# A change to a kernel

A Trainium2 kernel in Tile. Each change is traced through the code before it is run; then its result is given, and at the end why.

## The inputs

From the reference program:

~~~python
kernel_name = 'mk_decoder_preln_d1_seqx_r4_e43b97'
~~~

The reference program's inputs, by name, type and shape:

~~~text
x: float32 [16, 112, 512]
ctx_2048: float32 [16, 375, 512]
mask_BxS2_ik0: int32 [16, 375]
L0_attn_Wq: float32 [512, 512]
L0_attn_Wk: float32 [512, 512]
L0_attn_Wv: float32 [512, 512]
L0_attn_Wo: float32 [512, 512]
L0_attn_Wdown: float32 [32, 32]
L0_attn_Wup: float32 [32, 32]
L0_xattn_Wq: float32 [512, 512]
L0_xattn_bq: float32 [512]
L0_xattn_Wk: float32 [512, 512]
L0_xattn_bk: float32 [512]
L0_xattn_Wv: float32 [512, 512]
L0_xattn_bv: float32 [512]
L0_xattn_Wo: float32 [512, 512]
L0_xattn_bo: float32 [512]
L0_xattn_ln_gamma: float32 [512]
L0_xattn_ln_beta: float32 [512]
L0_xattn_residual_scale: float32 []
L0_ffn_W1: float32 [2048, 512]
L0_ffn_W2: float32 [512, 2048]
L0_ffn_W3: float32 [2048, 512]
~~~

## The kernel

This version passes the check below.

~~~python
import math
from contextlib import ExitStack
import concourse.bass as bass
import concourse.tile as tile
from concourse import mybir
from concourse.bass import ds, ts
from concourse.masks import make_identity
from concourse._compat import with_exitstack
F32 = mybir.dt.float32
I32 = mybir.dt.int32
U8 = mybir.dt.uint8
AF = mybir.ActivationFunctionType
ALU = mybir.AluOpType
AX = mybir.AxisListType
P = 128
B, S, D = 16, 112, 512
S2 = 375
NT = B * S
TT = NT // P
C = D // P
H, DH = 16, 32
HG = 4
KC = 3
KP = S2 // KC
FF = 2048
FC = FF // P
GB = 4
GT = GB * S
NG = B // GB
EPS = 1e-5
LIM = 1e4
SCALE = 1.0 / math.sqrt(DH)
CLIP = 50.0 * math.sqrt(DH)
FB = 2 * P
@with_exitstack
def decoder_layer(
    ctx: ExitStack,
    tc: tile.TileContext,
    x: bass.AP,
    ctx_t: bass.AP,
    mask_t: bass.AP,
    a_wq: bass.AP,
    a_wk: bass.AP,
    a_wv: bass.AP,
    a_wo_t: bass.AP,
    a_down: bass.AP,
    a_up_t: bass.AP,
    c_wq_t: bass.AP,
    c_bq: bass.AP,
    c_wk_t: bass.AP,
    c_bk: bass.AP,
    c_wv_t: bass.AP,
    c_bv: bass.AP,
    c_wo_t: bass.AP,
    c_bo: bass.AP,
    c_gamma: bass.AP,
    c_beta: bass.AP,
    c_rs: bass.AP,
    f_w1_t: bass.AP,
    f_w2_t: bass.AP,
    f_w3_t: bass.AP,
    out: bass.AP,
):
    nc = tc.nc
    keep = ctx.enter_context(tc.tile_pool(name="keep", bufs=1))
    ps = ctx.enter_context(tc.tile_pool(name="ps", bufs=2, space=bass.MemoryType.PSUM))
    def psum(tag, bufs, shape):
        return ps.tile(shape, F32, tag=tag, bufs=bufs, name=tag)
    ident = keep.tile([P, P], F32, name="ident")
    make_identity(nc, ident)
    eps_t = keep.tile([P, 1], F32, name="eps_t")
    nc.gpsimd.memset(eps_t, EPS)
    ones = keep.tile([P, DH], F32, name="ones")
    nc.gpsimd.memset(ones, 1.0)
    xr = keep.tile([P, TT, D], F32, name="xr")
    xyT = keep.tile([P, C, NT], F32, name="xyT")
    for t in range(TT):
        nc.sync.dma_start(out=xr[:, t, :], in_=x[ts(t, P), :])
    both = ExitStack()
    lnp = both.enter_context(tc.tile_pool(name="lnp", bufs=2))
    def ln_stats(src, mv, k):
        st = lnp.tile([P, 6], F32, tag="st", name="st")
        nc.vector.bn_stats(st, src)
        nc.vector.bn_aggr(mv[:, k, :], st)
    def ln_rstd(mv, n):
        rstd = lnp.tile([P, TT], F32, tag="rstd", name="rstd")
        nc.scalar.activation(rstd[:, :n], mv[:, :n, 1], AF.Sqrt, bias=eps_t)
        nc.vector.reciprocal(rstd[:, :n], rstd[:, :n])
        return rstd
    def normalise(dst, src, mv, rstd, k):
        nc.vector.tensor_scalar(
            dst, src, mv[:, k, 0:1], rstd[:, k : k + 1], op0=ALU.subtract, op1=ALU.mult
        )
    def nan_clean(dst, src, fin):
        nc.gpsimd.tensor_scalar(dst, src, LIM, -LIM, op0=ALU.min, op1=ALU.max)
        nc.vector.tensor_scalar(fin, src, 0.0, 0.0, op0=ALU.mult, op1=ALU.is_equal)
        nc.vector.scalar_tensor_tensor(
            dst, in0=src, scalar=0.0, in1=dst, op0=ALU.max, op1=ALU.min
        )
        nc.vector.copy_predicated(dst, fin, src)
    def nan_clean_bounded(dst, src):
        nc.gpsimd.tensor_scalar(dst, src, LIM, -LIM, op0=ALU.min, op1=ALU.max)
        nc.vector.scalar_tensor_tensor(
            dst, in0=src, scalar=0.0, in1=dst, op0=ALU.max, op1=ALU.min
        )
    def to_features(src, t):
        tr = psum("mm", 2, [P, C, P])
        for c in range(C):
            nc.tensor.transpose(tr[:, c, :], src[:, ts(c, P)], ident)
        nc.scalar.copy(xyT[:, :, ts(t, P)], tr)
    def project_tokens(w, t):
        acc = psum("mm", 2, [P, D])
        for c in range(C):
            nc.tensor.matmul(
                acc, xyT[:, c, ts(t, P)], w[:, c, :], start=(c == 0), stop=(c == C - 1)
            )
        return acc
    def score_pair(rows):
        t = psum("sc", 2, [P, 2, 512])
        return t, t[:rows, :, : HG * S].rearrange("p i (j s) -> p i j s", j=HG)
    def weighted_values(y, sums, v, es, first, last):
        n = v.shape[0]
        for j in range(C):
            for i in range(HG):
                nc.tensor.matmul(
                    y[ts(i, DH), j, :],
                    v[:, HG * j + i, :],
                    es(i)[:, j, :],
                    start=first and j == 0,
                    stop=last,
                    skip_group_check=True,
                )
        for i in range(HG):
            nc.tensor.matmul(
                sums[ts(i, DH), :, :], ones[:n, :], es(i), start=first, stop=last
            )
    def store_features(y, sums, b, scale):
        r = lnp.tile([P, C, S], F32, tag="r", name="r", bufs=1)
        nc.vector.reciprocal(r, sums)
        nc.vector.scalar_tensor_tensor(
            xyT[:, :, ts(b, S)], in0=y, scalar=scale, in1=r, op0=ALU.mult, op1=ALU.mult
        )
    def whole_tiles(g):
        return range((g * GT) // P, ((g + 1) * GT) // P)
    xw = both.enter_context(tc.tile_pool(name="xw", bufs=1))
    w_xq = xw.tile([P, C, D], F32, name="w_xq")
    w_xk = xw.tile([P, C, D], F32, name="w_xk")
    w_xv = xw.tile([P, C, D], F32, name="w_xv")
    w_xo = xw.tile([P, C, D], F32, name="w_xo")
    with ExitStack() as scope:
        sw = scope.enter_context(tc.tile_pool(name="sw", bufs=1))
        wq = sw.tile([P, C, D], F32, name="wq")
        wk = sw.tile([P, C, D], F32, name="wk")
        wv = sw.tile([P, C, D], F32, name="wv")
        wo = sw.tile([P, C, D], F32, name="wo")
        bd_down = sw.tile([P, P], F32, name="bd_down")
        bd_up = sw.tile([P, P], F32, name="bd_up")
        nc.gpsimd.memset(bd_down, 0.0)
        nc.gpsimd.memset(bd_up, 0.0)
        for i in range(HG):
            nc.scalar.dma_start(out=bd_down[ts(i, DH), ts(i, DH)], in_=a_down)
            nc.scalar.dma_start(out=bd_up[ts(i, DH), ts(i, DH)], in_=a_up_t)
        with tc.tile_pool(name="raw", bufs=2) as raw:
            for src, dst in ((a_wq, wq), (a_wk, wk), (a_wv, wv), (a_wo_t, wo)):
                w = raw.tile([P, C, D], F32, tag="w", name="w")
                nc.scalar.dma_start(out=w, in_=src.rearrange("(c p) n -> p c n", p=P))
                for m in range(C):
                    acc = psum("mm", 2, [P, D])
                    if dst is wo:
                        nc.tensor.matmul(acc, bd_up, w[:, m, :], start=True, stop=True)
                    else:
                        for j in range(C):
                            nc.tensor.matmul(
                                acc[:, ts(j, P)],
                                w[:, j, ts(m, P)],
                                bd_down,
                                start=True,
                                stop=True,
                            )
                    nc.scalar.copy(dst[:, m, :], acc)
        for w, src in ((w_xk, c_wk_t), (w_xv, c_wv_t), (w_xq, c_wq_t), (w_xo, c_wo_t)):
            nc.sync.dma_start(out=w, in_=src.rearrange("(c p) n -> p c n", p=P))
        qk = scope.enter_context(tc.tile_pool(name="qk", bufs=2))
        att = scope.enter_context(tc.tile_pool(name="att", bufs=4))
        mv1 = lnp.tile([P, TT, 2], F32, tag="mv", name="mv1")
        for t in range(TT):
            ln_stats(xr[:, t, :], mv1, t)
        rstd1 = ln_rstd(mv1, TT)
        for t in range(TT):
            xn = lnp.tile([P, D], F32, tag="xn", name="xn")
            normalise(xn, xr[:, t, :], mv1, rstd1, t)
            to_features(xn, t)
        for g in range(NG):
            qT = qk.tile([P, C, GT], F32, tag="qT", name="qT")
            kT = qk.tile([P, C, GT], F32, tag="kT", name="kT")
            for w, dst in ((wq, qT), (wk, kT)):
                for j in range(C):
                    acc = psum("mm", 2, [P, D])
                    for c in range(C):
                        nc.tensor.matmul(
                            acc[:, :GT],
                            w[:, c, ts(j, P)],
                            xyT[:, c, ts(g, GT)],
                            start=(c == 0),
                            stop=(c == C - 1),
                        )
                    nc.scalar.copy(dst[:, j, :], acc[:, :GT])
            vs = []
            for bl in range(GB):
                b = g * GB + bl
                acc = psum("mm", 2, [P, D])
                for c in range(C):
                    nc.tensor.matmul(
                        acc[:S, :],
                        xyT[:, c, ts(b, S)],
                        wv[:, c, :],
                        start=(c == 0),
                        stop=(c == C - 1),
                    )
                v = att.tile([S, H, DH], F32, tag="v", name="v", bufs=5)
                nc.scalar.copy(v.rearrange("p h r -> p (h r)"), acc[:S, :])
                vs.append(v)
            for bl in range(GB):
                b = g * GB + bl
                scs = [score_pair(S) for _ in range(2)]
                for j in range(C):
                    for i in range(HG):
                        r = ds(i * DH, DH)
                        nc.tensor.matmul(
                            scs[i // 2][1][:, i % 2, j, :],
                            qT[r, j, ts(bl, S)],
                            kT[r, j, ts(bl, S)],
                            start=True,
                            stop=True,
                        )
                eTs = []
                for _, sc in scs:
                    mx = att.tile([S, 2, HG], F32, tag="mx", name="mx")
                    nc.vector.tensor_reduce(mx, sc, AX.X, ALU.max)
                    e = att.tile([S, 2, HG, S], F32, tag="e", name="e", bufs=3)
                    nc.vector.tensor_tensor(
                        e, sc, mx.unsqueeze(3).to_broadcast([S, 2, HG, S]), ALU.subtract
                    )
                    nc.scalar.activation(e, e, AF.Exp, scale=SCALE)
                    for i in range(2):
                        tr = psum("mm", 2, [P, C, P])
                        for j in range(C):
                            nc.tensor.transpose(tr[:S, j, :S], e[:, i, j, :], ident[:S, :S])
                        eT = att.tile([S, HG, S], F32, tag="eT", name="eT", bufs=8)
                        nc.scalar.copy(eT, tr[:S, :, :S])
                        eTs.append(eT)
                y = psum("ys", 2, [P, C, S])
                sums = psum("ys", 2, [P, C, S])
                weighted_values(y, sums, vs[bl], lambda i: eTs[i], True, True)
                store_features(y, sums, b, 1.0)
            tiles = whole_tiles(g)
            mv = lnp.tile([P, TT, 2], F32, tag="mv", name="mv2")
            for k, t in enumerate(tiles):
                acc = project_tokens(wo, t)
                nc.vector.tensor_tensor(xr[:, t, :], acc, xr[:, t, :], ALU.add)
                ln_stats(xr[:, t, :], mv, k)
            rstd = ln_rstd(mv, len(tiles))
            for k, t in enumerate(tiles):
                xn = lnp.tile([P, D], F32, tag="xn", name="xn")
                normalise(xn, xr[:, t, :], mv, rstd, k)
                hs = lnp.tile([P, D], F32, tag="hs", name="hs")
                nan_clean_bounded(hs, xn)
                to_features(hs, t)
    with ExitStack() as scope:
        xc = scope.enter_context(tc.tile_pool(name="xc", bufs=1))
        xp = scope.enter_context(tc.tile_pool(name="xp", bufs=2))
        bq = xc.tile([P, C], F32, name="bq")
        bk = xc.tile([P, C], F32, name="bk")
        nc.scalar.dma_start(out=bq, in_=c_bq)
        nc.scalar.dma_start(out=bk, in_=c_bk)
        rows = {}
        for name, src in (("bv", c_bv), ("bo", c_bo), ("gamma", c_gamma), ("beta", c_beta)):
            rows[name] = xc.tile([P, D], F32, name=name)
            nc.scalar.dma_start(out=rows[name], in_=src.partition_broadcast(P))
        rs = xc.tile([P, 1], F32, name="rs")
        nc.scalar.dma_start(out=rs, in_=c_rs.partition_broadcast(P))
        nc.vector.tensor_scalar(rs, rs, 0.0, 0.3, op0=ALU.max, op1=ALU.min)
        mi = xc.tile([KP, B * KC], I32, name="mi")
        nc.scalar.dma_start(out=mi, in_=mask_t)
        hi = xc.tile([KP, B * KC], F32, name="hi")
        nc.vector.tensor_scalar(hi, mi, 0.5, 2.0 * CLIP, op0=ALU.is_gt, op1=ALU.mult)
        nc.vector.tensor_scalar(hi, hi, -CLIP, None, op0=ALU.add)
        zero = xc.tile([KP, B * KC], F32, name="zero")
        nc.vector.tensor_scalar(zero, hi, 0.0, None, op0=ALU.min)
        def queries(g):
            qT = xp.tile([P, C, GT], F32, tag="qT", name="qT")
            for j in range(C):
                acc = psum("mm", 2, [P, D])
                for c in range(C):
                    nc.tensor.matmul(
                        acc[:, :GT],
                        w_xq[:, c, ts(j, P)],
                        xyT[:, c, ts(g, GT)],
                        start=(c == 0),
                        stop=(c == C - 1),
                    )
                raw = xp.tile([P, GT], F32, tag="qraw", name="raw")
                nc.scalar.activation(raw, acc[:, :GT], AF.Identity, bias=bq[:, j : j + 1])
                fin = xp.tile([P, GT], U8, tag="qfin", name="fin")
                nan_clean(qT[:, j, :], raw, fin)
            return qT
        def keys_values(b):
            craw = xp.tile([P, C, S2], F32, tag="craw", name="craw", bufs=1)
            nc.sync.dma_start(out=craw, in_=ctx_t[b])
            cT = xp.tile([P, C, S2], F32, tag="cT", name="cT")
            for half in range(2):
                fin = xp.tile([P, 2, S2], U8, tag="cfin", name="fin")
                nan_clean(cT[:, ts(half, 2), :], craw[:, ts(half, 2), :], fin)
            kT = xp.tile([P, C, S2], F32, tag="kT", name="kT")
            for half in range(2):
                raw = xp.tile([P, 2, S2], F32, tag="kraw", name="raw")
                for jj in range(2):
                    j = 2 * half + jj
                    acc = psum("mm", 2, [P, D])
                    for c in range(C):
                        nc.tensor.matmul(
                            acc[:, :S2],
                            w_xk[:, c, ts(j, P)],
                            cT[:, c, :],
                            start=(c == 0),
                            stop=(c == C - 1),
                        )
                    nc.scalar.activation(
                        raw[:, jj, :], acc[:, :S2], AF.Identity, bias=bk[:, j : j + 1]
                    )
                fin = xp.tile([P, 2, S2], U8, tag="cfin", name="fin")
                nan_clean(kT[:, ts(half, 2), :], raw, fin)
            v = xp.tile([KP, KC, H, DH], F32, tag="v", name="v")
            for kc in range(KC):
                acc = psum("mm", 2, [P, D])
                for c in range(C):
                    nc.tensor.matmul(
                        acc[:KP, :],
                        cT[:, c, ts(kc, KP)],
                        w_xv[:, c, :],
                        start=(c == 0),
                        stop=(c == C - 1),
                    )
                raw = xp.tile([KP, H, DH], F32, tag="vraw", name="raw")
                nc.vector.tensor_tensor(
                    raw.rearrange("p h r -> p (h r)"), acc[:KP, :], rows["bv"][:KP, :], ALU.add
                )
                fin = xp.tile([KP, H, DH], U8, tag="vfin", name="fin")
                nan_clean(v[:, kc, :, :], raw, fin)
            return kT, v
        def attend(b, qT, kT, v):
            bl = b % GB
            y = psum("ys", 2, [P, C, S])
            sums = psum("ys", 2, [P, C, S])
            for kc in range(KC):
                scs = [score_pair(KP) for _ in range(2)]
                for j in range(C):
                    for i in range(HG):
                        r = ds(i * DH, DH)
                        nc.tensor.matmul(
                            scs[i // 2][1][:, i % 2, j, :],
                            kT[r, j, ts(kc, KP)],
                            qT[r, j, ts(bl, S)],
                            start=True,
                            stop=True,
                        )
                k = b * KC + kc
                es = []
                for _, sc in scs:
                    e = xp.tile([KP, 2, HG, S], F32, tag="e", name="e", bufs=5)
                    nc.vector.tensor_scalar(
                        e, sc, -CLIP, hi[:, k : k + 1], op0=ALU.max, op1=ALU.min
                    )
                    nc.vector.scalar_tensor_tensor(
                        e, in0=sc, scalar=zero[:, k : k + 1], in1=e, op0=ALU.min, op1=ALU.max
                    )
                    nc.scalar.activation(e, e, AF.Exp, scale=SCALE)
                    es.append(e)
                weighted_values(
                    y, sums, v[:, kc, :, :], lambda i: es[i // 2][:, i % 2], kc == 0, kc == KC - 1
                )
            store_features(y, sums, b, 1.0 / (1.0 + 1e-8))
        ahead = keys_values(0)
        for g in range(NG):
            qT = queries(g)
            for b in range(g * GB, (g + 1) * GB):
                kT, v = ahead
                if b + 1 < B:
                    ahead = keys_values(b + 1)
                attend(b, qT, kT, v)
            tiles = whole_tiles(g)
            mvd = lnp.tile([P, TT, 2], F32, tag="mv", name="mvd")
            deltas = []
            for k, t in enumerate(tiles):
                acc = project_tokens(w_xo, t)
                raw = lnp.tile([P, D], F32, tag="xn", name="raw")
                nc.vector.tensor_tensor(raw, acc, rows["bo"], ALU.add)
                d = xp.tile([P, D], F32, tag="d", name="d", bufs=4)
                fin = lnp.tile([P, D], U8, tag="fin", name="fin")
                nan_clean(d, raw, fin)
                nc.vector.tensor_scalar(d, d, rs, None, op0=ALU.mult)
                ln_stats(d, mvd, k)
                deltas.append(d)
            rstd = ln_rstd(mvd, len(tiles))
            mv = lnp.tile([P, TT, 2], F32, tag="mv", name="mv3")
            for k, t in enumerate(tiles):
                d = deltas[k]
                normalise(d, d, mvd, rstd, k)
                nc.gpsimd.tensor_tensor(d, d, rows["gamma"], ALU.mult)
                nc.gpsimd.tensor_tensor(d, d, rows["beta"], ALU.add)
                nc.vector.tensor_tensor(xr[:, t, :], d, xr[:, t, :], ALU.add)
                ln_stats(xr[:, t, :], mv, k)
            rstd = ln_rstd(mv, len(tiles))
            for k, t in enumerate(tiles):
                xn = lnp.tile([P, D], F32, tag="hs", name="xn")
                normalise(xn, xr[:, t, :], mv, rstd, k)
                to_features(xn, t)
    both.close()
    fw = ctx.enter_context(tc.tile_pool(name="fw", bufs=1))
    w1 = fw.tile([P, C, FF], F32, name="w1")
    w3 = fw.tile([P, C, FF], F32, name="w3")
    w2 = fw.tile([P, FC, D], F32, name="w2")
    for q in range(4):
        for w, src in ((w1, f_w1_t), (w3, f_w3_t)):
            nc.sync.dma_start(
                out=w[:, :, ts(q, FF // 4)],
                in_=src[:, ts(q, FF // 4)].rearrange("(c p) f -> p c f", p=P),
            )
    hp = ctx.enter_context(tc.tile_pool(name="hp", bufs=2))
    with tc.tile_pool(name="had", bufs=2) as had:
        h_a = had.tile([P, P], F32, tag="h", name="h_a")
        nc.vector.tensor_copy(h_a, ident)
        n = 1
        while n < P:
            h_b = had.tile([P, P], F32, tag="h", name="h_b")
            a = h_a.rearrange("p (m two n) -> p m two n", two=2, n=n)
            o = h_b.rearrange("p (m two n) -> p m two n", two=2, n=n)
            nc.vector.tensor_tensor(o[:, :, 0, :], a[:, :, 0, :], a[:, :, 1, :], ALU.add)
            nc.vector.tensor_tensor(o[:, :, 1, :], a[:, :, 0, :], a[:, :, 1, :], ALU.subtract)
            h_a = h_b
            n *= 2
        for c in range(FC):
            raw = had.tile([P, D], F32, tag="raw", name="raw")
            nc.scalar.dma_start(out=raw, in_=f_w2_t[ts(c, P), :])
            acc = psum("mm", 2, [P, D])
            nc.tensor.matmul(acc, h_a, raw, start=True, stop=True)
            nc.scalar.activation(w2[:, c, :], acc, AF.Copy, scale=1.0 / math.sqrt(FF))
        n = 1
        while n < FC:
            for m in range(0, FC, 2 * n):
                for u in range(0, n, 2):
                    k = min(2, n)
                    a = w2[:, m + u : m + u + k, :]
                    b_ = w2[:, m + n + u : m + n + u + k, :]
                    diff = had.tile([P, 2, D], F32, tag="diff", name="diff")
                    nc.vector.tensor_tensor(diff[:, :k, :], a, b_, ALU.subtract)
                    nc.vector.tensor_tensor(a, a, b_, ALU.add)
                    nc.scalar.copy(b_, diff[:, :k, :])
            n *= 2
    for f in range(NT // FB):
        hT = hp.tile([P, FC, FB], F32, tag="hT", name="hT")
        for c in range(FC):
            up = psum("sc", 2, [P, 2, 512])
            for half, w in enumerate((w1, w3)):
                for k in range(C):
                    nc.tensor.matmul(
                        up[:, half, :FB],
                        w[:, k, ts(c, P)],
                        xyT[:, k, ts(f, FB)],
                        start=(k == 0),
                        stop=(k == C - 1),
                    )
            gate = hp.tile([P, FB], F32, tag="gate", name="gate")
            nc.scalar.activation(gate, up[:, 0, :FB], AF.Silu)
            nc.vector.tensor_tensor(hT[:, c, :], up[:, 1, :FB], gate, ALU.mult)
        for k in range(FB // P):
            t = f * (FB // P) + k
            acc = psum("mm", 2, [P, D])
            for c in range(FC):
                nc.tensor.matmul(
                    acc, hT[:, c, ts(k, P)], w2[:, c, :], start=(c == 0), stop=(c == FC - 1)
                )
            o = hp.tile([P, D], F32, tag="o", name="o")
            nc.vector.tensor_tensor(o, acc, xr[:, t, :], ALU.add)
            nc.sync.dma_start(out=out[ts(t, P), :], in_=o)
def kernel(**inputs):
    import numpy as np
    import concourse.bacc as bacc
    from concourse.bass_utils import run_bass_kernel_spmd
    a = {k: np.asarray(v) for k, v in inputs.items()}
    laid = {
        "x": a["x"].reshape(NT, D),
        "ctx": a["ctx_2048"].reshape(B, S2, C, P).transpose(0, 3, 2, 1),
        "mask": a["mask_BxS2_ik0"].reshape(B * KC, KP).T,
        "a_wq": a["L0_attn_Wq"],
        "a_wk": a["L0_attn_Wk"],
        "a_wv": a["L0_attn_Wv"],
        "a_wo": a["L0_attn_Wo"].T,
        "a_down": a["L0_attn_Wdown"],
        "a_up": a["L0_attn_Wup"].T,
        "c_wq": a["L0_xattn_Wq"].T,
        "c_bq": a["L0_xattn_bq"].reshape(C, P).T,
        "c_wk": a["L0_xattn_Wk"].T,
        "c_bk": a["L0_xattn_bk"].reshape(C, P).T,
        "c_wv": a["L0_xattn_Wv"].T,
        "c_bv": a["L0_xattn_bv"],
        "c_wo": a["L0_xattn_Wo"].T,
        "c_bo": a["L0_xattn_bo"],
        "c_gamma": a["L0_xattn_ln_gamma"],
        "c_beta": a["L0_xattn_ln_beta"],
        "c_rs": a["L0_xattn_residual_scale"].reshape(1),
        "f_w1": a["L0_ffn_W1"].T,
        "f_w2": a["L0_ffn_W2"].T,
        "f_w3": a["L0_ffn_W3"].T,
    }
    nc = bacc.Bacc("TRN2", target_bir_lowering=False, num_devices=1)
    arrays, args = {}, []
    for name, v in laid.items():
        v = np.ascontiguousarray(v)
        arrays[f"in_{name}"] = v
        args.append(
            nc.dram_tensor(
                f"in_{name}", v.shape, mybir.dt.from_np(v.dtype), kind="ExternalInput"
            ).ap()
        )
    args.append(nc.dram_tensor("out_y", (NT, D), F32, kind="ExternalOutput").ap())
    with tile.TileContext(nc) as tc:
        decoder_layer(tc, *args)
    r = run_bass_kernel_spmd(nc, [arrays], core_ids=[0])
    return r.results[0]["out_y"].reshape(B, S, D)
~~~

## The check

Each version is built for the chip and then run in the instruction-level simulator with its race detector on. The run must end, and the outputs must be finite and agree with the reference within bounds. A version can fail by a data race, a semaphore race, a deadlock, NaN or inf, wrong values, a read of memory that it has not written, or a refusal by the build. The simulator fills memory that was never written with NaN and refuses most reads of bytes that still belong to an earlier tile. Tile gives a tile its slot at its first write; tiles of one tag take their slots in the order in which the code first writes them, while other ready work may be reordered; a deadlock over slots is found when the kernel is built. The race detector takes semaphore waits and drains, with what follows from them, as order. Queue order serves between TensorE's matmuls and transposes, except in the row-tile case below; on another engine it does not order a compute instruction's write after an earlier compute instruction's read, whatever the distance. It also counts as data races, when nothing orders them, two engines on one PSUM bank and 32-partition quadrant, reads included; two matmuls from different row tiles of one tiling mode into one bank and quadrant; and two Pool instructions in which different Q7 cores both read or both write the same 16 partitions, the cores being counted from each operand's start partition. A wait on an engine's compute instruction covers its earlier compute instructions. Most reads of SBUF or PSUM bytes last written under another tensor's name are refused, padding included.

## Change 1, to the kernel above

~~~diff
--- before.py
+++ after.py
@@ -33,7 +33,7 @@
 CLIP = 50.0 * math.sqrt(DH)
 FB = 2 * P
 @with_exitstack
-def decoder_layer(
+def general_layer(
     ctx: ExitStack,
     tc: tile.TileContext,
     x: bass.AP,
@@ -483,6 +483,624 @@
             o = hp.tile([P, D], F32, tag="o", name="o")
             nc.vector.tensor_tensor(o, acc, xr[:, t, :], ALU.add)
             nc.sync.dma_start(out=out[ts(t, P), :], in_=o)
+class Filler:
+    def __init__(self):
+        self.queue = []
+        self.owed = 0.0
+    def add(self, *pieces):
+        self.queue.extend(pieces)
+    def fill(self, us):
+        self.owed += us
+        while self.queue and self.owed > 0:
+            took = next(self.queue[0], None)
+            if took is None:
+                self.queue.pop(0)
+            else:
+                self.owed -= took
+    def drain(self):
+        self.owed = 0.0
+        self.fill(1e9)
+        self.owed = 0.0
+@with_exitstack
+def finite_layer(
+    ctx: ExitStack,
+    tc: tile.TileContext,
+    unfit: bass.AP,
+    x: bass.AP,
+    ctx_t: bass.AP,
+    mask_t: bass.AP,
+    a_wq: bass.AP,
+    a_wk: bass.AP,
+    a_wv: bass.AP,
+    a_wo_t: bass.AP,
+    a_down: bass.AP,
+    a_up_t: bass.AP,
+    c_wq_t: bass.AP,
+    c_bq: bass.AP,
+    c_wk_t: bass.AP,
+    c_bk: bass.AP,
+    c_wv_t: bass.AP,
+    c_bv: bass.AP,
+    c_wo_t: bass.AP,
+    c_bo: bass.AP,
+    c_gamma: bass.AP,
+    c_beta: bass.AP,
+    c_rs: bass.AP,
+    f_w1_t: bass.AP,
+    f_w2_t: bass.AP,
+    f_w3_t: bass.AP,
+    out: bass.AP,
+):
+    nc = tc.nc
+    keep = ctx.enter_context(tc.tile_pool(name="keep", bufs=1))
+    ps = ctx.enter_context(tc.tile_pool(name="ps", bufs=2, space=bass.MemoryType.PSUM))
+    wt = ctx.enter_context(tc.tile_pool(name="wt", bufs=8))
+    ln = ctx.enter_context(tc.tile_pool(name="ln", bufs=2))
+    ev = ExitStack()
+    bigp = ev.enter_context(tc.tile_pool(name="bigp", bufs=6))
+    evp = ev.enter_context(tc.tile_pool(name="evp", bufs=4))
+    def psum(tag, shape):
+        return ps.tile(shape, F32, tag=tag, bufs=2, name=tag)
+    def weight(name):
+        return wt.tile([P, C, D], F32, tag="w", name=name)
+    def big(name):
+        return bigp.tile([P, C, GT], F32, tag="big", name=name)
+    def pair(name):
+        return evp.tile([P, 2, HG, S], F32, tag="e", name=name)
+    def values(name):
+        return evp.tile([P, H, DH], F32, tag="v", name=name, bufs=5)
+    def row(name):
+        return ln.tile([P, D], F32, tag="row", name=name, bufs=4)
+    raws = [weight(n) for n in ("raw_q", "raw_k", "raw_v")]
+    wq, wk, wv, wo = (weight(n) for n in ("wq", "wk", "wv", "wo"))
+    xk = weight("xk")
+    def load_weight(w, src):
+        nc.sync.dma_start(out=w, in_=src.rearrange("(c p) n -> p c n", p=P))
+    xr = keep.tile([P, TT, D], F32, name="xr")
+    def load_x(tiles):
+        for t in tiles:
+            nc.sync.dma_start(out=xr[:, t, :], in_=x[ts(t, P), :])
+    read = [range(0, 4), range(4, 7), range(7, 11), range(11, 14)]
+    whole = [range((g * GT) // P, ((g + 1) * GT) // P) for g in range(NG)]
+    bd_down = keep.tile([P, P], F32, name="bd_down")
+    bd_up = keep.tile([P, P], F32, name="bd_up")
+    nc.gpsimd.memset(bd_down, 0.0)
+    nc.gpsimd.memset(bd_up, 0.0)
+    for i in range(HG):
+        nc.scalar.dma_start(out=bd_down[ts(i, DH), ts(i, DH)], in_=a_down)
+    load_weight(raws[0], a_wq)
+    load_x(read[0])
+    load_weight(raws[1], a_wk)
+    load_weight(raws[2], a_wv)
+    for i in range(HG):
+        nc.scalar.dma_start(out=bd_up[ts(i, DH), ts(i, DH)], in_=a_up_t)
+    load_x(read[1])
+    load_weight(wo, a_wo_t)
+    load_x(read[2])
+    load_x(read[3])
+    load_weight(xk, c_wk_t)
+    ident = keep.tile([P, P], F32, name="ident")
+    make_identity(nc, ident)
+    eps_t = keep.tile([P, 1], F32, name="eps_t")
+    nc.gpsimd.memset(eps_t, EPS)
+    ones = keep.tile([P, P], F32, name="ones")
+    nc.gpsimd.memset(ones, 1.0)
+    xyT = keep.tile([P, C, NT], F32, name="xyT")
+    seen = keep.tile([P, 4 * TT * 2 + (B + NG) * C], F32, name="seen")
+    mv = seen[:, : 4 * TT * 2].rearrange("p (l t s) -> p l t s", l=4, s=2)
+    ssq = seen[:, 4 * TT * 2 :].rearrange("p (b j) -> p b j", j=C)
+    bq = keep.tile([P, C], F32, name="bq")
+    bk = keep.tile([P, C], F32, name="bk")
+    bv = keep.tile([P, C], F32, name="bv")
+    nc.gpsimd.dma_start(out=bq, in_=c_bq)
+    nc.gpsimd.dma_start(out=bk, in_=c_bk)
+    nc.gpsimd.dma_start(out=bv, in_=c_bv.rearrange("(c p) -> p c", p=P))
+    rows = {}
+    for name, src in (("bo", c_bo), ("gamma", c_gamma)):
+        rows[name] = keep.tile([P, D], F32, name=name)
+        nc.gpsimd.dma_start(out=rows[name], in_=src.partition_broadcast(P))
+    rs = keep.tile([P, 1], F32, name="rs")
+    nc.gpsimd.dma_start(out=rs, in_=c_rs.partition_broadcast(P))
+    nc.gpsimd.tensor_scalar(rs, rs, 0.0, 0.3, op0=ALU.max, op1=ALU.min)
+    rs2 = keep.tile([P, 1], F32, name="rs2")
+    nc.gpsimd.tensor_tensor(rs2, rs, rs, ALU.mult)
+    mi = keep.tile([KP, B * KC], I32, name="mi")
+    nc.gpsimd.dma_start(out=mi, in_=mask_t)
+    hi = keep.tile([KP, B * KC], F32, name="hi")
+    nc.gpsimd.tensor_scalar(hi, mi, 0.5, 2.0 * CLIP, op0=ALU.is_gt, op1=ALU.mult)
+    nc.gpsimd.tensor_scalar(hi, hi, -CLIP, None, op0=ALU.add)
+    def stats(src, l, t):
+        st = ln.tile([P, 6], F32, tag="st", name="st")
+        nc.vector.bn_stats(st, src)
+        nc.vector.bn_aggr(mv[:, l, t, :], st)
+    def rstd_of(l, tiles, scale=1.0):
+        rstd = ln.tile([P, TT], F32, tag="rstd", name="rstd", bufs=4)
+        r = rstd[:, : len(tiles)]
+        nc.scalar.activation(
+            r, mv[:, l, tiles[0] : tiles[-1] + 1, 1], AF.Sqrt, bias=eps_t, scale=scale
+        )
+        nc.vector.reciprocal(r, r)
+        return rstd
+    def normalised(l, tiles, rstd, k):
+        xn = row("xn")
+        t = tiles[k]
+        nc.vector.tensor_scalar(
+            xn,
+            xr[:, t, :],
+            mv[:, l, t, 0:1],
+            rstd[:, k : k + 1],
+            op0=ALU.subtract,
+            op1=ALU.mult,
+        )
+        return xn
+    class Norm:
+        def __init__(self, l, tiles):
+            self.l, self.tiles = l, tiles
+        def start(self, with_stats):
+            if with_stats:
+                for t in self.tiles:
+                    stats(xr[:, t, :], self.l, t)
+            self.rstd = rstd_of(self.l, self.tiles)
+            self.xn = [normalised(self.l, self.tiles, self.rstd, k) for k in range(2)]
+        def begin(self):
+            self.start(True)
+            yield 0.0
+        def transposes(self):
+            for k, t in enumerate(self.tiles):
+                tr = psum("mm", [P, C, P])
+                for c in range(C):
+                    nc.tensor.transpose(tr[:, c, :], self.xn[k][:, ts(c, P)], ident)
+                nc.scalar.copy(xyT[:, :, ts(t, P)], tr)
+                if k + 2 < len(self.tiles):
+                    self.xn.append(normalised(self.l, self.tiles, self.rstd, k + 2))
+                yield 0.5
+            if self.l == 1:
+                beta = row("beta")
+                nc.gpsimd.dma_start(out=beta, in_=c_beta.partition_broadcast(P))
+                for t in self.tiles:
+                    nc.gpsimd.tensor_tensor(xr[:, t, :], xr[:, t, :], beta, ALU.add)
+    def fold(dst, src, bd, turned):
+        for m in range(C):
+            acc = psum("mm", [P, D])
+            if turned:
+                for j in range(C):
+                    nc.tensor.matmul(
+                        acc[:, ts(j, P)], src[:, j, ts(m, P)], bd, start=True, stop=True
+                    )
+            else:
+                nc.tensor.matmul(acc, bd, src[:, m, :], start=True, stop=True)
+            nc.scalar.copy(dst[:, m, :], acc)
+            yield 0.9
+    def features(dst, w, src, n, bias=None):
+        for j in range(C):
+            acc = psum("mm", [P, D])
+            for c in range(C):
+                nc.tensor.matmul(
+                    acc[:, :n], w[:, c, ts(j, P)], src[:, c, :], start=(c == 0), stop=(c == C - 1)
+                )
+            if bias is None:
+                nc.scalar.copy(dst[:, j, :n], acc[:, :n])
+            else:
+                nc.scalar.activation(
+                    dst[:, j, :n], acc[:, :n], AF.Identity, bias=bias[:, j : j + 1]
+                )
+            yield n * 4 / 600.0
+    def squares(src, n, k):
+        for j in range(C):
+            junk = ln.tile([P, GT], F32, tag="r", name="junk")
+            nc.vector.tensor_tensor_reduce(
+                junk[:, :n],
+                src[:, j, :n],
+                src[:, j, :n],
+                1.0,
+                0.0,
+                ALU.mult,
+                ALU.add,
+                ssq[:, k, j : j + 1],
+            )
+    def token_rows(dst, w, src):
+        n = src.shape[2]
+        acc = psum("mm", [P, D])
+        for c in range(C):
+            nc.tensor.matmul(
+                acc[:n, :], src[:, c, :], w[:, c, :], start=(c == 0), stop=(c == C - 1)
+            )
+        nc.scalar.copy(dst[:n].rearrange("p h r -> p (h r)"), acc[:n, :])
+    def project(w, t):
+        acc = psum("mm", [P, D])
+        for c in range(C):
+            nc.tensor.matmul(
+                acc, xyT[:, c, ts(t, P)], w[:, c, :], start=(c == 0), stop=(c == C - 1)
+            )
+        return acc
+    def scores(k_of, q_of, rows_):
+        scs = [psum("sc", [P, 2, 512]) for _ in range(2)]
+        views = [
+            s[:rows_, :, : HG * S].rearrange("p i (j s) -> p i j s", j=HG) for s in scs
+        ]
+        for j in range(C):
+            for i in range(HG):
+                nc.tensor.matmul(
+                    views[i // 2][:, i % 2, j, :], k_of(i, j), q_of(i, j), start=True, stop=True
+                )
+        return views
+    def weighted_values(y, sums, v, es, first, last):
+        n = v.shape[0]
+        for j in range(C):
+            for i in range(HG):
+                nc.tensor.matmul(
+                    y[ts(i, DH), j, :],
+                    v[:, HG * j + i, :],
+                    es[i // 2][:n, i % 2, j, :],
+                    start=first and j == 0,
+                    stop=last,
+                    skip_group_check=True,
+                )
+        for i in range(HG):
+            nc.tensor.matmul(
+                sums[ts(i, DH), :, :], ones[:n, :DH], es[i // 2][:n, i % 2], start=first, stop=last
+            )
+    def store_features(y, sums, b, scale):
+        r = ln.tile([P, C, S], F32, tag="r", name="r")
+        nc.vector.reciprocal(r, sums)
+        nc.vector.scalar_tensor_tensor(
+            xyT[:, :, ts(b, S)], in0=y, scalar=scale, in1=r, op0=ALU.mult, op1=ALU.mult
+        )
+    class Group:
+        def __init__(self, g):
+            self.g, self.v = g, []
+        def queries(self):
+            self.q = big("qT")
+            yield from features(self.q, wq, xyT[:, :, ts(self.g, GT)], GT)
+        def keys(self):
+            self.k = big("kT")
+            yield from features(self.k, wk, xyT[:, :, ts(self.g, GT)], GT)
+        def values(self, bls):
+            for bl in bls:
+                v = values("v")
+                token_rows(v[:S], wv, xyT[:, :, ds(self.g * GT + bl * S, S)])
+                self.v.append(v)
+                yield 3.5
+    def after_self(tiles, norm):
+        for t in tiles:
+            acc = project(wo, t)
+            nc.vector.tensor_tensor(xr[:, t, :], acc, xr[:, t, :], ALU.add)
+            stats(xr[:, t, :], norm.l, t)
+            yield 3.5
+        norm.start(False)
+    def self_attention(b, grp, f, us):
+        bl = b % GB
+        scs = scores(
+            lambda i, j: grp.q[ds(i * DH, DH), j, ts(bl, S)],
+            lambda i, j: grp.k[ds(i * DH, DH), j, ts(bl, S)],
+            S,
+        )
+        es = []
+        for sc in scs:
+            mx = ln.tile([S, 2, HG], F32, tag="mx", name="mx")
+            nc.vector.reduce_max(mx, sc, axis=AX.X)
+            e = pair("e")[:S]
+            nc.vector.tensor_tensor(
+                e, sc, mx.unsqueeze(3).to_broadcast([S, 2, HG, S]), ALU.subtract
+            )
+            nc.scalar.activation(e, e, AF.Exp, scale=SCALE)
+            es.append(e)
+        f.fill(0.35 * us)
+        eTs = []
+        for e, share in zip(es, (0.2, 0.2)):
+            tr = psum("sc", [P, 2, 512])
+            trv = tr[:S, :, : HG * S].rearrange("p i (j s) -> p i j s", j=HG)
+            for i in range(2):
+                for j in range(C):
+                    nc.tensor.transpose(trv[:, i, j, :], e[:, i, j, :], ident[:S, :S])
+            eT = pair("eT")
+            nc.scalar.copy(eT[:S], trv)
+            eTs.append(eT)
+            f.fill(share * us)
+        y = psum("ys", [P, C, S])
+        sums = psum("ys", [P, C, S])
+        weighted_values(y, sums, grp.v[bl][:S], eTs, True, True)
+        store_features(y, sums, b, 1.0)
+        f.drain()
+    class Keys:
+        def __init__(self, b):
+            self.b, self.v = b, []
+            self.c = big("cT")
+            nc.sync.dma_start(out=self.c[:, :, :S2], in_=ctx_t[b])
+        def keys(self):
+            self.k = big("kT")
+            yield from features(self.k, xk, self.c[:, :, :S2], S2, bk)
+            squares(self.k, S2, self.b)
+        def values(self):
+            for kc in range(KC):
+                v = values("v")
+                token_rows(v[:KP], xv, self.c[:, :, ts(kc, KP)])
+                self.v.append(v)
+                yield 3.5
+    class Queries:
+        def __init__(self, g):
+            self.g = g
+        def pieces(self):
+            self.q = big("qT")
+            yield from features(self.q, xq, xyT[:, :, ts(self.g, GT)], GT, bq)
+            squares(self.q, GT, B + self.g)
+    def output_bias():
+        rep = row("rep")
+        repv = rep.rearrange("p (c m) -> p c m", c=C)
+        for c in range(C):
+            nc.gpsimd.tensor_scalar(repv[:, c, :], ones, bv[:, c : c + 1], None, op0=ALU.mult)
+        yield 0.0
+        acc = psum("mm", [P, D])
+        for c in range(C):
+            nc.tensor.matmul(
+                acc, repv[:, c, :], xo[:, c, :], start=(c == 0), stop=(c == C - 1)
+            )
+        nc.vector.tensor_tensor(rows["bo"], acc, rows["bo"], ALU.add)
+        yield 3.5
+    def after_cross(tiles, norm):
+        ds_ = []
+        for t in tiles:
+            acc = project(xo, t)
+            d = row("d")
+            nc.vector.tensor_tensor(d, acc, rows["bo"], ALU.add)
+            stats(d, 2, t)
+            ds_.append(d)
+            yield 3.5
+        rstd = rstd_of(2, tiles, rs2)
+        nc.vector.tensor_scalar(
+            rstd[:, : len(tiles)], rstd[:, : len(tiles)], rs, None, op0=ALU.mult
+        )
+        for k, t in enumerate(tiles):
+            d = ds_[k]
+            nc.vector.scalar_tensor_tensor(
+                d,
+                in0=d,
+                scalar=mv[:, 2, t, 0:1],
+                in1=rows["gamma"],
+                op0=ALU.subtract,
+                op1=ALU.mult,
+            )
+            nc.vector.scalar_tensor_tensor(
+                xr[:, t, :],
+                in0=d,
+                scalar=rstd[:, k : k + 1],
+                in1=xr[:, t, :],
+                op0=ALU.mult,
+                op1=ALU.add,
+            )
+            stats(xr[:, t, :], norm.l, t)
+        norm.start(False)
+    class Cross:
+        def __init__(self):
+            self.late = None
+        def step(self, b, kc, q, keys):
+            bl = b % GB
+            scs = scores(
+                lambda i, j: keys.k[ds(i * DH, DH), j, ts(kc, KP)],
+                lambda i, j: q[ds(i * DH, DH), j, ts(bl, S)],
+                KP,
+            )
+            n = b * KC + kc
+            es = []
+            for sc in scs:
+                e = pair("e")
+                nc.vector.tensor_scalar(
+                    e[:KP], sc, -CLIP, hi[:, n : n + 1], op0=ALU.max, op1=ALU.min
+                )
+                nc.scalar.activation(e[:KP], e[:KP], AF.Exp, scale=SCALE)
+                es.append(e)
+            self.finish()
+            self.late = (b, kc, keys.v[kc][:KP], es)
+        def finish(self):
+            if self.late is None:
+                return
+            b, kc, v, es = self.late
+            self.late = None
+            if kc == 0:
+                self.y = psum("ys", [P, C, S])
+                self.sums = psum("ys", [P, C, S])
+            weighted_values(self.y, self.sums, v, es, kc == 0, kc == KC - 1)
+            if kc == KC - 1:
+                store_features(self.y, self.sums, b, 1.0 / (1.0 + 1e-8))
+    class Hidden:
+        def __init__(self, f):
+            self.f, self.t = f, None
+        def pieces(self, chunks):
+            for c in chunks:
+                if self.t is None:
+                    self.t = fw.tile([P, FC, FB], F32, tag="hT", name="hT", bufs=2)
+                up = psum("sc", [P, 2, 512])
+                for half, w in enumerate((w1, w3)):
+                    for k in range(C):
+                        nc.tensor.matmul(
+                            up[:, half, :FB],
+                            w[c // C][:, k, ts(c % C, P)],
+                            xyT[:, k, ts(self.f, FB)],
+                            start=(k == 0),
+                            stop=(k == C - 1),
+                        )
+                gate = ln.tile([P, FB], F32, tag="r", name="gate")
+                nc.scalar.activation(gate, up[:, 0, :FB], AF.Silu)
+                nc.vector.tensor_tensor(self.t[:, c, :], up[:, 1, :FB], gate, ALU.mult)
+                yield 3.5
+    w1, w3 = [], []
+    def load_ffn(n):
+        for q in range(len(w1), n):
+            for ws, src in ((w1, f_w1_t), (w3, f_w3_t)):
+                w = weight("f")
+                load_weight(w, src[:, ts(q, D)])
+                ws.append(w)
+    pe = ctx.enter_context(tc.manual_schedule(engines={mybir.EngineType.PE}))
+    f = Filler()
+    n1 = [Norm(0, r) for r in read]
+    n2 = [Norm(1, r) for r in whole]
+    n3 = [Norm(3, r) for r in whole]
+    grp = [Group(g) for g in range(NG)]
+    n1[0].start(True)
+    f.add(fold(wq, raws[0], bd_down, True))
+    f.add(n1[0].transposes(), grp[0].queries())
+    f.add(fold(wk, raws[1], bd_down, True), grp[0].keys())
+    f.add(fold(wv, raws[2], bd_down, True), grp[0].values(range(GB)))
+    f.drain()
+    xv = weight("xv")
+    xq = weight("xq")
+    xo = weight("xo")
+    kv = []
+    qs = []
+    def lay(b, us, *pieces):
+        f.add(*pieces)
+        self_attention(b, grp[b // GB], f, us)
+    n1[1].start(True)
+    lay(0, 13, n1[1].transposes(), grp[1].queries())
+    lay(1, 12, grp[1].keys())
+    lay(2, 11, fold(wo, wo, bd_up, False), grp[1].values(range(2)))
+    load_weight(xv, c_wv_t)
+    load_weight(xq, c_wq_t)
+    load_weight(xo, c_wo_t)
+    n1[2].start(True)
+    lay(3, 9, n1[2].transposes(), grp[1].values(range(2, GB)))
+    lay(4, 10, after_self(whole[0], n2[0]))
+    lay(5, 12, grp[2].queries())
+    lay(6, 14, grp[2].keys(), n2[0].transposes())
+    n1[3].start(True)
+    lay(7, 16, n1[3].transposes(), grp[2].values(range(GB)))
+    lay(8, 14, after_self(whole[1], n2[1]))
+    lay(9, 12, grp[3].queries())
+    lay(10, 14, grp[3].keys(), n2[1].transposes())
+    lay(11, 14, grp[3].values(range(GB)))
+    kv.append(Keys(0))
+    lay(12, 14, after_self(whole[2], n2[2]), output_bias())
+    lay(13, 12, kv[0].keys(), n2[2].transposes())
+    lay(14, 11, kv[0].values())
+    kv.append(Keys(1))
+    qs.append(Queries(0))
+    lay(15, 12, qs[0].pieces())
+    load_ffn(2)
+    cross = Cross()
+    n3w = None
+    hidden = [Hidden(n) for n in range(NT // FB)]
+    for b in range(B):
+        g, bl = divmod(b, GB)
+        us = 0.0
+        if b + 2 < B:
+            kv.append(Keys(b + 2))
+        if b + 1 < B:
+            f.add(kv[b + 1].keys())
+            us += 20.5
+        if bl == 0:
+            if g == 0:
+                f.add(after_self(whole[3], n2[3]))
+            elif g < 3:
+                f.add(after_cross(whole[g - 1], n3[g - 1]))
+            us += 13.0 if g < 3 else 0.0
+        if b + 1 < B:
+            f.add(kv[b + 1].values())
+        if bl == 2:
+            if g < 3:
+                f.add(n2[3].transposes() if g == 0 else n3[g - 1].transposes())
+                us += 2.0
+            if g + 1 < NG:
+                qs.append(Queries(g + 1))
+                f.add(qs[g + 1].pieces())
+                us += 12.0
+        if b == B - 1:
+            f.add(after_cross(whole[2], n3[2]))
+            us += 10.5
+        for kc in range(KC):
+            cross.step(b, kc, qs[g].q, kv[b])
+            f.fill(us / KC)
+        f.drain()
+    cross.finish()
+    ev.close()
+    fw = ctx.enter_context(tc.tile_pool(name="fw", bufs=1, reuse_waits="tile"))
+    w2 = fw.tile([P, FC, D], F32, name="w2")
+    def hadamard():
+        h_a = ident
+        n = 1
+        while n < P:
+            h_b = keep.tile([P, P], F32, name=f"h{n}") if n == P // 2 else (bd_up, bd_down)[
+                (n.bit_length()) % 2
+            ]
+            a = h_a.rearrange("p (m two n) -> p m two n", two=2, n=n)
+            o = h_b.rearrange("p (m two n) -> p m two n", two=2, n=n)
+            nc.vector.tensor_tensor(o[:, :, 0, :], a[:, :, 0, :], a[:, :, 1, :], ALU.add)
+            nc.vector.tensor_tensor(o[:, :, 1, :], a[:, :, 0, :], a[:, :, 1, :], ALU.subtract)
+            h_a = h_b
+            n *= 2
+        for c in range(FC):
+            raw = row("raw")
+            nc.scalar.dma_start(out=raw, in_=f_w2_t[ts(c, P), :])
+            acc = psum("mm", [P, D])
+            nc.tensor.matmul(acc, h_a, raw, start=True, stop=True)
+            nc.scalar.activation(w2[:, c, :], acc, AF.Copy, scale=1.0 / math.sqrt(FF))
+            yield 0.9
+        n = 1
+        while n < FC:
+            for m in range(0, FC, 2 * n):
+                for u in range(n):
+                    a = w2[:, m + u, :]
+                    b_ = w2[:, m + n + u, :]
+                    diff = row("diff")
+                    nc.vector.tensor_tensor(diff, a, b_, ALU.subtract)
+                    nc.vector.tensor_tensor(a, a, b_, ALU.add)
+                    nc.scalar.copy(b_, diff)
+            n *= 2
+    def output(blk):
+        for k in range(FB // P):
+            t = blk.f * (FB // P) + k
+            acc = psum("mm", [P, D])
+            for c in range(FC):
+                nc.tensor.matmul(
+                    acc,
+                    blk.t[:, c, ts(k, P)],
+                    w2[:, c, :],
+                    start=(c == 0),
+                    stop=(c == FC - 1),
+                )
+            o = row("o")
+            nc.vector.tensor_tensor(o, acc, xr[:, t, :], ALU.add)
+            nc.sync.dma_start(out=out[ts(t, P), :], in_=o)
+            yield 13.7
+    load_ffn(4)
+    had = hadamard()
+    for piece in (
+        hidden[0].pieces(range(4)),
+        n3[2].transposes(),
+        after_cross(whole[3], n3[3]),
+        hidden[0].pieces(range(4, FC)),
+        n3[3].transposes(),
+        hidden[1].pieces(range(4)),
+    ):
+        for _ in piece:
+            pass
+    for c in range(4, FC):
+        next(had, None)
+        next(had, None)
+        for _ in hidden[1].pieces([c]):
+            pass
+    for _ in had:
+        pass
+    good = ln.tile([P, seen.shape[1]], F32, tag="good", name="good", bufs=1)
+    nc.vector.tensor_scalar(good, seen, 0.0, 0.0, op0=ALU.mult, op1=ALU.is_equal)
+    count = ln.tile([P, 1], F32, tag="count", name="count", bufs=1)
+    nc.vector.tensor_reduce(count, good, axis=AX.X, op=ALU.min)
+    total = psum("ys", [P, C, S])
+    nc.tensor.matmul(total[:1, 0, :1], count, ones[:, :1], start=True, stop=True)
+    nc.vector.tensor_scalar(unfit, total[:1, 0, :1], P - 0.5, None, op0=ALU.is_lt)
+    for blk in range(NT // FB):
+        for _ in output(hidden[blk]):
+            pass
+        if blk + 2 < NT // FB:
+            for _ in hidden[blk + 2].pieces(range(FC)):
+                pass
+@with_exitstack
+def decoder_layer(ctx: ExitStack, tc: tile.TileContext, *args):
+    nc = tc.nc
+    flag = ctx.enter_context(tc.tile_pool(name="flag", bufs=1))
+    unfit = flag.tile([1, 1], I32, name="unfit")
+    finite_layer(tc, unfit, *args)
+    with tc.If(nc.values_load(unfit, min_val=0, max_val=1, skip_runtime_bounds_check_because="a comparison gives 0 or 1") > 0):
+        general_layer(tc, *args)
 def kernel(**inputs):
     import numpy as np
     import concourse.bacc as bacc
~~~

### Trace

1. The diff, in order.
   - The old function becomes `general_layer`, body unchanged.
   - `Filler` only orders emission of generators.
   - `finite_layer` is new. Pools: `keep`, `ps` (mm 2, sc 2, ys 2), `wt` (8), `ln`, `bigp` (6), `evp` (e 4, v 5), later `fw`. PE is put under `manual_schedule`.
   - The new `decoder_layer` holds `unfit` [1,1] I32 and puts `general_layer` under `tc.If`.

2. SBUF space, padded to 32 bytes per partition.
   - `keep`: xr and xyT 57344; bd_down, bd_up, ident, ones and h64 2560; seen 768; bo and gamma 4096; six small tiles 192; mi and hi 384. Total 65344.
   - `wt`: 8 x 8192 = 65536.
   - `ln`: row 8192, r 3584, good 768, st 64, rstd 256, mx 64, count 32. Total 12960.
   - `bigp` 6 x 7168 = 43008; `evp` 14336 + 10240. Together 67584.
   - With `flag` 32 the sum is 211456 against about 212,800, so about 1,350 bytes remain. After `ev.close()`, `fw` takes 32768 + 2 x 16384 = 65536, under the 67584 freed.
   - `general_layer` peaks in its cross scope at about 102208 + 108736 = 210944, plus 32. It fits, since `finite_layer` has closed its pools by then.
   - PSUM is 2 + 4 + 2 = 8 banks in each.

3. Are the `xyT` columns overwritten too early?
   - `whole` is 0-2, 3-6, 7-9, 10-13; `read` is 0-3, 4-6, 7-10, 11-13.
   - Group 0 (columns 0-447) has q, k and v before `lay(0`. Group 1 gets q in lay 0, k in lay 1, v in lays 2 and 3, before lay 4 stores column 448 onward. Groups 2 and 3 finish values in lays 7 and 11.
   - `after_self(whole[0]` in lay 4 reads columns 0-383 after b=0..3. `n2[0].transposes()` overwrites them in lay 6. Tile 3 (384-511) belongs to `whole[1]`, projected in lay 8 after b=7.
   - `Queries(0)` in lay 15 needs tile 3 normalised, which lay 10 does. `Queries(2)` at b=6 needs tile 10, which b=2 does.
   - `after_cross(whole[0]` at b=4 needs b=3 stored; `self.finish()` inside step (4, 0) precedes `f.fill`. The last group follows `cross.finish()`. The order holds.

4. Could the `v` tag, five slots with PE fixed, lock up?
   - Self: v5 in lay 2 needs v0 (b=0), v7 in lay 3 needs v2, v11 in lay 7 needs v6, v15 in lay 11 needs v10. All were read earlier on PE.
   - Cross: the third value tile for b+1 needs (b, kc=0), read when step kc=1 calls `finish`. At b=0 the share is 33.5/3 = 11.2: after kc=0 four keys and one projection, after kc=1 three projections, after kc=2 the values. At b=1 the share is 6.83: three keys; one key and two values; the third value after kc=2. At b=2 it is 11.5: after kc=0 four keys and one value; the third value comes after kc=1. No value tile is early.

5. The `big` tag, six slots.
   - At b=2 the live set is qs0, cT3, kT2, cT4, kT3 and then qs1: exactly six. At b=3 it is qs0, qs1, cT4, kT3, cT5 and kT4, with cT3 and kT2 finished: six again.
   - Strict rotation would hand kT3 the slot of qs0, still needed at b=3, and PE could not advance. Slots come from a free pool, so kT3 takes a finished one such as cT2 or kT1. No cycle.

6. The `w` tag, eight slots.
   - raw x3, wq, wk, wv, wo, xk fill it; xv, xq and xo take the raw slots after the folds.
   - `load_ffn(2)` needs four: wq, wk and wv are done, and the fourth waits for wo, last read by `after_self(whole[3]` at b=0. Even if the sync queue held cT2 behind it, cT2 is first needed at b=1, and the b=0 work uses cT1, loaded earlier.
   - The last load of `load_ffn(4)` waits for xo, read by `after_cross(whole[3]`. Before that PE runs only chunks 0-3, on `w1[0]` and `w3[0]`. This resolves.

7. The `row`, `e`, `ys` and `sc` tags.
   - `row`: `after_cross(whole[1]` at b=8 holds four d rows; the earlier xn rows were consumed at b=6. At lay 12 two xn rows plus rep make three. Before `after_cross(whole[3]`, n3[2] has been transposed.
   - `e`: two new and two late tiles make four; `finish` frees the late pair before the next step. In self attention e and eT make four.
   - `ys`: y and sums are freed by `store_features`. `sc` in self attention is reused for transposes after DVE has read the scores.

8. PSUM hazards.
   - Scores from row tiles i=0..3 go to `views[i // 2][:, i % 2`, four different banks. Reuse passes through a reader that PE waits on.
   - In `weighted_values`, `start=first and j == 0` clears the bank for quadrant i; later j find bits clear and overwrite. The Trainium skill's PSUM page states this clearing per bank and quadrant; groups in different quadrants are independent, and the interposed fillers use mm banks.
   - `up[:, 0]` and `up[:, 1]` are separate banks, so the ACT and DVE reads do not meet.

9. Values.
   - Dropping `nan_clean` is exact for finite data inside 1e4, and rows normalised over 512 stay below 23.
   - Mask: hi is +CLIP or -CLIP, and min(max(sc, -CLIP), hi) equals the old clamp.
   - The v bias moves to `bo` through bv @ xo, valid since weights sum to one.
   - Scaling by rs: sqrt(rs2 * var + eps), then times rs, equals normalising rs * d. Beta is added once, after `n2` has read xr and before `after_cross`.
   - Hadamard: ident, bd_down, bd_up and so on, with n=64 writing h64 from bd_up. No step reads what it writes.

10. Is `seen` fully written before `good`? mv has four layers x 14 tiles: layers 0, 1, 2 and 3 from `start(True)`, `after_self` and `after_cross` over all ranges. ssq has rows 0-15 from keys and 16-19 from queries. All 192 columns are written. count sums to 128 when all are finite, `is_lt` 127.5 gives 0, and the branch is skipped.

11. Legality. Pool touches only SBUF operands starting at partition 0. DVE reads one PSUM input per instruction. `c_bv.rearrange("(c p) -> p c")` has a strided last dim; the DMA page of the Trainium skill says one descriptor per element, here 512, a speed matter. Whether the builder accepts `reuse_waits`, `manual_schedule` and `values_load` as used is not visible in the printed lines.

12. Weighing. No certain fault was found. The riskiest access is kT3's first write with six `big` tiles live at b=2, closed by free-pool allocation and the finished cT2 and kT1. Next is the SBUF margin of about 1,350 bytes. The forecast is that the version passes, with a slot deadlock or a builder refusal as the residual risks.

Verdict before the run: it passes the check (chance of passing: 70 in 100).

### Result

The version passed the check. It also gave the right result on a Trainium2 chip.

## Why change 1 passed

A near version deadlocked:

~~~text
DeadlockException: Deadlock detected!
Tile d_5699 (needed by I-5700, InstTensorTensor from kernel.py::844) is waiting for a slot of tag 'row' of pool 'ln' (bufs=4); all of that tag's slots are held by d_5679, d_5689, xn_5633, xn_5635.
Tile mm_5745 (needed by I-5746, InstMatmult from kernel.py::652) is waiting for a slot of tag 'mm' (without tag= or offset=, a tile's tag is its name) of pool 'ps' (bufs=2); all of that tag's slots are held by mm_5694, mm_5704.
If the tiles on a line above must be live at the same time, raise bufs= for their tag or give some of them another tag.
  line 1145, in kernel: with tile.TileContext(nc) as tc:
~~~

From that version to this one:

~~~diff
--- before.py
+++ after.py
@@ -655,4 +655,9 @@
                     self.xn.append(normalised(self.l, self.tiles, self.rstd, k + 2))
                 yield 0.5
+            if self.l == 1:
+                beta = row("beta")
+                nc.gpsimd.dma_start(out=beta, in_=c_beta.partition_broadcast(P))
+                for t in self.tiles:
+                    nc.gpsimd.tensor_tensor(xr[:, t, :], xr[:, t, :], beta, ALU.add)
     def fold(dst, src, bd, turned):
         for m in range(C):
@@ -764,8 +769,4 @@
             yield 3.5
         norm.start(False)
-        beta = row("beta")
-        nc.gpsimd.dma_start(out=beta, in_=c_beta.partition_broadcast(P))
-        for t in tiles:
-            nc.gpsimd.tensor_tensor(xr[:, t, :], xr[:, t, :], beta, ALU.add)
     def self_attention(b, grp, f, us):
         bl = b % GB
@@ -1063,15 +1064,14 @@
     load_ffn(4)
     had = hadamard()
-    last = after_cross(whole[3], n3[3])
-    for _ in last:
-        pass
-    for _ in n3[2].transposes():
-        pass
-    for _ in hidden[0].pieces(range(FC)):
-        pass
-    for _ in hidden[1].pieces(range(4)):
-        pass
-    for _ in n3[3].transposes():
-        pass
+    for piece in (
+        hidden[0].pieces(range(4)),
+        n3[2].transposes(),
+        after_cross(whole[3], n3[3]),
+        hidden[0].pieces(range(4, FC)),
+        n3[3].transposes(),
+        hidden[1].pieces(range(4)),
+    ):
+        for _ in piece:
+            pass
     for c in range(4, FC):
         next(had, None)
~~~

The easiest place to break is the four-slot `row` tag at the end of the cross-attention phase. `after_cross(whole[2], n3[2])` ends with `norm.start(False)`, which writes two xn rows that stay live until `n3[2].transposes()` reads them on PE. `after_cross(whole[3], n3[3])` covers tiles 10-13 and keeps four `d` rows live together, because `rstd_of(2, tiles, rs2)` needs the statistics of all four before any `d` is consumed. Two plus four exceeds `bufs=4`.

The near version ran `after_cross(whole[3], n3[3])` before `n3[2].transposes()`. Its message shows this state: d_5699 waits while d_5679, d_5689, xn_5633 and xn_5635 hold every `row` slot. The mm line follows: mm_5694 and mm_5704 likely hold accumulators whose add cannot write a `d`, so I-5746, by its line 652 the transpose in `Norm.transposes` that would read the xn rows, waits too. PE order is fixed by `tc.manual_schedule(engines={mybir.EngineType.PE})`, so the later transposes cannot move ahead and free the xn rows.

Here the tuple places `n3[2].transposes()` before `after_cross(whole[3], n3[3])`. The xn rows are released first, and four `d` rows fit four slots. The rule, that a tile waits until a slot of its tag is free, is stated by the message; the counts come from the code.

The trace in hindsight. Step 7 decided it: "Before `after_cross(whole[3]`, n3[2] has been transposed." That is the order the near version lacked. Step 12 instead ranked the `big` tag and the SBUF margin highest; neither is what broke nearby.

Two counts are off. Steps 5 and 12 count six live `big` tiles at b=2; `kv[b + 1].values()` reads cT3 on PE before `qs[g + 1].pieces()` writes qs1, so five are live there, and six at b=3. Step 2's "about 102208 + 108736 = 210944" recounts with 32-byte padding to 102240 + 108832 = 211072, plus 32 for `flag`, still below about 212,800.

Step 5 rests on free-pool allocation, and step 11 left builder acceptance of `reuse_waits`, `manual_schedule` and `values_load` open; the passing build settles acceptance and that no slot cycle remains. No printed result says whether the `general_layer` branch ran with the flag set.

To carry over. When PE order is fixed by hand, count at each phase boundary the tiles of a tag still waiting for a later PE read plus those the next piece keeps live together, and compare the sum with `bufs`.
